# A change to a kernel

A Trainium2 kernel in Tile for eight cores. Each change is traced through the code before it is run; then its result is given, and at the end why.

## The inputs

From the reference program:

~~~python
kernel_name = 'mk_seq_preln_d1_jaxref_r4_f66671'
~~~

The reference program's inputs, by name, type and shape, before any split over the cores:

~~~text
L0_attn_x: bfloat16 [2, 2048, 256]
L0_attn_Wq: bfloat16 [256, 256]
L0_attn_bq: bfloat16 [256]
L0_attn_Wk: bfloat16 [256, 256]
L0_attn_bk: bfloat16 [256]
L0_attn_Wv: bfloat16 [256, 256]
L0_attn_bv: bfloat16 [256]
L0_attn_Wo: bfloat16 [256, 256]
L0_attn_bo: bfloat16 [256]
L0_ffn_w_gate: bfloat16 [704, 256]
L0_ffn_w_up: bfloat16 [704, 256]
L0_ffn_w_down: bfloat16 [256, 704]
~~~

## The kernel

This version passes the check below.

~~~python
import math
import numpy as np
import ml_dtypes
import concourse.bass as bass
import concourse.tile as tile
from concourse import mybir
from concourse.libnrt import get_dma_mask_from_physical, logical_to_physical_core_id
BF = mybir.dt.bfloat16
F32 = mybir.dt.float32
I32 = mybir.dt.int32
I16 = mybir.dt.int16
OP = mybir.AluOpType
AF = mybir.ActivationFunctionType
AX = mybir.AxisListType
POOL = mybir.EngineType.Pool
T = 2048
D = 256
NB = 4
GROUP8 = [list(range(8))]
NoSync = mybir.DependencyInfo(mybir.DependencyClass.NoSync, mybir.DependencyReason.DATA)
def input_shard_spec():
    return {
        "L0_attn_x": ("core_a", None, None),
        "L0_attn_Wq": (("core_b", "hbm"), None),
        "L0_attn_Wk": (("core_b", "hbm"), None),
        "L0_attn_Wv": (("core_b", "hbm"), None),
        "L0_attn_bq": (("core_b", "hbm"),),
        "L0_attn_bk": (("core_b", "hbm"),),
        "L0_ffn_w_gate": (("core_a", "core_b", "hbm"), None),
        "L0_ffn_w_up": (("core_a", "core_b", "hbm"), None),
        "L0_ffn_w_down": (("core_a", "core_b", "hbm"), None),
    }
def _consts():
    bf = ml_dtypes.bfloat16
    ident = np.eye(128, dtype=np.float32)
    perm = np.zeros((128, 128), np.float32)
    fold = np.zeros((128, 128), np.float32)
    for h in range(4):
        for r in range(16):
            perm[h * 16 + r, 32 * h + r] = 1.0
            if r < 8:
                perm[h * 16 + r + 8, 32 * h + 16 + r] = -1.0
            else:
                perm[h * 16 + r - 8, 32 * h + 16 + r] = 1.0
            fold[32 * h + r, 32 * h + r] = 1.0
            fold[32 * h + 16 + r, 32 * h + r] = 1.0
    aug = np.zeros((128, 128), np.float32)
    hsel = np.zeros((128, 128), np.float32)
    for h in range(4):
        aug[32 * h : 32 * h + 32, 32 * h + 16] = -1.125
        hsel[16 * h : 16 * h + 16, 32 * h : 32 * h + 32] = 1.0 / 16
    kk, qq = np.meshgrid(np.arange(128), np.arange(128), indexing="ij")
    neg = np.where(kk > qq, -1e30, 0.0)
    tri = np.where(kk > qq, 0.0, 1.0)
    cb = np.concatenate([ident, perm, fold, aug, neg, tri, hsel], axis=1).astype(bf)
    pos = np.arange(1, T + 1, dtype=np.float64)
    theta = 2500.0 ** (-2.0 * np.arange(8) / 16)
    rope = np.zeros((128, T), np.float64)
    for h in range(4):
        for r in range(16):
            rope[32 * h + r] = np.cos(pos * theta[r % 8])
            rope[32 * h + 16 + r] = np.sin(pos * theta[r % 8])
    cf = np.zeros((128, 6), np.float32)
    cf[16::32, 0] = 1.0
    cf[:, 1] = -0.5
    for h in range(4):
        cf[32 * h : 32 * h + 32, 2 + h % 2] = 1.0
    cf[:, 4] = 1.0 - cf[:, 0]
    first = np.concatenate([cb, cf.view(np.uint16).view(bf), rope[:, 0:512].astype(bf)], axis=1)
    grow = np.ones((128, 2, 512))
    for w in range(2):
        grow[16::32, w, :] = np.minimum(np.sqrt(2 * np.log(pos[:512])) / 3.7, 1.0)
        grow[:, w, :] *= cf[:, 2 + w : 3 + w]
    return np.ascontiguousarray(first).view(np.float32), rope[:, 512:].astype(bf), grow.astype(bf)
class _Counted:
    def __init__(self, eng, kind):
        self._eng, self._kind, self.ns = eng, kind, 0.0
    def take(self):
        ns, self.ns = self.ns, 0.0
        return ns
    def __getattr__(self, name):
        fn = getattr(self._eng, name)
        def call(*args, **kw):
            o = kw.get("out", args[0] if args else None)
            src = kw.get("in_", kw.get("in0", kw.get("rhs", o)))
            n = src.free_size() if self._kind == "pe" else max(o.free_size(), src.free_size())
            if self._kind == "pe":
                self.ns += 0.52 * (128 if name == "transpose" else n) + 5
            else:
                psum = src.space == bass.MemoryType.PSUM
                rate = 1.05
                if name == "tensor_copy" and src.dtype == BF:
                    rate = 0.52
                elif name in ("tensor_scalar", "scalar_tensor_tensor") and psum:
                    rate = 1.16
                elif name in ("tensor_scalar", "tensor_single_scalar") and src.dtype != F32:
                    rate = 0.4
                elif name == "tensor_tensor" and src.dtype == BF and kw["in1"].dtype == BF:
                    rate = 0.52 if kw["in1"].ndim == 3 and kw["in1"].shape[1] != n // 16 else 0.8
                self.ns += 68 + rate * n
            return fn(*args, **kw)
        return call
DV = 0
AHEAD = 2000
class _Thread:
    def __init__(self, gen, ready=0.0):
        self.gen, self.ready = gen, ready
def kernel(tc, ins, outs):
    nc = tc.nc
    V = _Counted(nc.vector, "dve")
    PE = _Counted(nc.tensor, "pe")
    out = outs[0]
    x = ins["L0_attn_x"]
    cb_np, rope_np, grow_np = _consts()
    cb_d = nc.inline_tensor(cb_np, name="cb")
    rope_d = nc.inline_tensor(rope_np, name="rope")
    grow_d = nc.inline_tensor(grow_np, name="grow")
    pid = nc.sync.partition_id()
    tok0 = (pid & 3) * 128
    with (
        tc.sbuf_pool(name="const", bufs=1) as cp,
        tc.sbuf_pool(name="work", bufs=2) as wp,
        tc.sbuf_pool(name="pp", bufs=6) as pp,
        tc.psum_pool(name="psS", bufs=2) as psS,
        tc.psum_pool(name="psO", bufs=1) as psO,
        tc.psum_pool(name="psM", bufs=3) as psM,
    ):
        cb_t = cp.tile([128, 710], F32, name="cb_s")
        cb = cb_t[:].bitcast(BF)
        grow = cp.tile([128, 2, 512], BF, name="grow_s")
        rope_t = cp.tile([128, T - 512], BF, name="rope_s")
        xt = [cp.tile([128, 4, D], BF, name=f"xt{j}") for j in range(NB)]
        xres = cp.tile([128, NB, D], BF, name="xres")
        wnat = cp.tile([64, 3, D], BF, name="wnat")
        bvc = cp.tile([128, 2], BF, name="bvc")
        bo2 = cp.tile([128, D], F32, name="bo2")
        bcol = cp.tile([64, 2], BF, name="bcol")
        bo_r = cp.tile([128, D], BF, name="bo_r")
        xrb = cp.tile([128, NB, D], F32, name="xrb")
        wo_n = cp.tile([128, 2, 256], BF, name="wo_n")
        wt = cp.tile([128, 688], BF, name="wt")
        vx = [cp.tile([128, 4, 4, 32], BF, name=f"vx{j}") for j in range(NB)]
        qT = [[cp.tile([128, 512], BF, name=f"qT{j}{w}") for w in range(2)] for j in range(NB)]
        kT = [cp.tile([128, 512], BF, name=f"kT{j}") for j in range(NB)]
        yall = [cp.tile([128, D], BF, name=f"yall{j}") for j in range(NB)]
        oall = [cp.tile([128, 8, D], BF, name=f"oall{j}") for j in range(NB)]
        wall = cp.tile([128, 8, 608], BF, name="wall")
        piece = cp.tile([128, 608], BF, name="piece")
        rlok = cp.tile([128, NB, 2, 16], BF, name="rlok")
        ones = cp.tile([128, 16], BF, name="ones")
        fsend = cp.tile([16, 1], F32, name="fsend")
        frecv = cp.tile([16, 8], F32, name="frecv")
        ident = cb[:, 0:128]
        perm = cb[0:64, 128:256]
        fold = cb[:, 256:384]
        augpat = cb[:, 384:512]
        hsel = cb[0:64, 768:896]
        neg = cb[:, 512:640]
        tri = cb[:, 640:768]
        cf = cb_t[:, 448:454]
        kaug, nhalf, notaug = cf[:, 0:1], cf[:, 1:2], cf[:, 4:5]
        hmask = [cf[:, 2:3], cf[:, 3:4]]
        def rope(j):
            return cb[:, 908:1420] if j == 0 else rope_t[:, j * 512 - 512 : j * 512]
        def xblk(j):
            return x[0, j * 512 : (j + 1) * 512, :].rearrange("(t p) f -> p t f", p=128)
        warm = wp.tile([128, 1], F32, name="warm")
        nc.vector.memset(warm[:], 0.0)
        nc.gpsimd.memset(ones[:], 1.0)
        wz = cp.tile([128, 512], BF, name="wz")
        nc.vector.memset(wz[:], 0.0)
        nc.scalar.activation(out=warm[:], in_=warm[:], func=AF.Exp)
        nc.sync.dma_start(out=xt[0][:], in_=xblk(0))
        nc.sync.dma_start(out=cb_t[:], in_=cb_d[:])
        for i, n in enumerate(("q", "k")):
            nc.gpsimd.dma_start(
                out=bcol[:, i : i + 1], in_=ins[f"L0_attn_b{n}"][:].rearrange("(p o) -> p o", o=1)
            )
        for i, n in ((1, "k"), (0, "q"), (2, "v")):
            nc.sync.dma_start(out=wnat[:, i, :], in_=ins[f"L0_attn_W{n}"][:, :])
        nc.sync.dma_start(out=xt[1][:], in_=xblk(1))
        nc.sync.dma_start(out=grow[:], in_=grow_d[:])
        nc.gpsimd.dma_start(out=bvc[:], in_=ins["L0_attn_bv"][:].rearrange("(k p) -> p k", k=2))
        for j in range(NB):
            (nc.gpsimd if j else nc.vector).memset(vx[j][:], 1.0)
        nc.vector.memset(wt[64:128, 0:512], 0.0)
        nc.sync.dma_start(out=wt[0:88, 0:256], in_=ins["L0_ffn_w_gate"][:, :])
        nc.sync.dma_start(out=wt[0:88, 256:512], in_=ins["L0_ffn_w_up"][:, :])
        nc.sync.dma_start(
            out=wt[:, 512:688], in_=ins["L0_ffn_w_down"][:, :].rearrange("r (c k) -> (r c) k", c=4)
        )
        nc.sync.dma_start(out=rope_t[:], in_=rope_d[:])
        nc.sync.dma_start(out=xt[2][:], in_=xblk(2))
        nc.sync.dma_start(
            out=wo_n[:], in_=ins["L0_attn_Wo"][:, :].rearrange("(a p) f -> p a f", p=128)
        )
        nc.sync.dma_start(out=xt[3][:], in_=xblk(3))
        nc.sync.dma_start(
            out=bo_r[:], in_=ins["L0_attn_bo"][:].rearrange("(o p) -> o p", o=1).to_broadcast([128, D])
        )
        for j in range(NB):
            nc.sync.dma_start(out=xres[:, j, :], in_=x[0, bass.ds(tok0 + j * 512, 128), :])
        with tc.collective(
            replica_groups=GROUP8,
            shared_outs=[wall[:], frecv[:], *[t[:] for t in yall], *[t[:] for t in oall]],
            sems=2 + 2 * NB,
        ) as cc:
            wsem, ysem, osem = cc.sems[0], cc.sems[1 : 1 + NB], cc.sems[1 + NB : 1 + 2 * NB]
            fsem = cc.sems[1 + 2 * NB]
            obank = {}
            olist = {}
            pend = []
            def stats(src, n, tag):
                st = wp.tile([128, n, 6], F32, name=f"st{tag}")
                mv = wp.tile([128, n, 2], F32, name=f"mv{tag}")
                for t in range(n):
                    V.bn_stats(out=st[:, t, :], in_=src[:, t, :])
                for t in range(n):
                    V.bn_aggr(out=mv[:, t, :], in_=st[:, t, :])
                return mv
            def rstd(mv, n, tag):
                ve = wp.tile([128, n], F32, name=f"ve{tag}")
                nc.gpsimd.tensor_scalar(
                    out=ve[:], in0=mv[:, :, 1], scalar1=1e-5, scalar2=1.0, op0=OP.add, op1=OP.mult
                )
                rs = wp.tile([128, n], F32, name=f"rs{tag}")
                nc.gpsimd.tensor_tensor(out=rs[:], in0=ve[:], in1=nhalf.to_broadcast([128, n]), op=OP.pow)
                return rs
            def normed(src, mv, rs, n, xh):
                for t in range(n):
                    V.tensor_scalar(
                        out=xh[:, t, :], in0=src[:, t, :], scalar1=mv[:, t, 0:1], scalar2=rs[:, t : t + 1],
                        op0=OP.subtract, op1=OP.mult,
                    )
            wqk = cp.tile([128, 2, 2, 128], BF, name="wqk")
            wv = cp.tile([128, 2, 64], BF, name="wv")
            bext = cp.tile([128, 3], F32, name="bext")
            augm = cp.tile([128, 128], BF, name="augm")
            def proj_weights():
                p1 = psM.tile([128, 2, 2, 128], F32, name="m")
                for i in range(2):
                    for kt in range(2):
                        PE.matmul(
                            p1[:, i, kt, :], lhsT=wnat[:, i, kt * 128 : kt * 128 + 128], rhs=perm,
                            start=True, stop=True,
                        )
                nc.scalar.copy(out=wqk[:], in_=p1[:])
                p2 = psM.tile([128, 2, 64], F32, name="m")
                for kt in range(2):
                    PE.matmul(
                        p2[:, kt, :], lhsT=wnat[:, 2, kt * 128 : kt * 128 + 128],
                        rhs=ident[0:64, 0:64], start=True, stop=True,
                    )
                nc.scalar.copy(out=wv[:], in_=p2[:])
                l1 = wp.tile([64, 1], F32, name="l1")
                V.tensor_reduce(
                    out=l1[:], in_=wnat[:, 1, :], axis=AX.X, op=OP.add, apply_absolute_value=True
                )
                ab = wp.tile([64, 1], F32, name="ab")
                V.tensor_reduce(
                    out=ab[:], in_=bcol[:, 1:2], axis=AX.X, op=OP.max, apply_absolute_value=True
                )
                ksz = wp.tile([64, 1], BF, name="ksz")
                V.scalar_tensor_tensor(
                    out=ksz[:], in0=l1[:], scalar=1.2533 / 16, in1=ab[:], op0=OP.mult, op1=OP.add
                )
                p3 = psM.tile([128, 3], F32, name="m")
                for i in range(2):
                    PE.matmul(
                        p3[:, i : i + 1], lhsT=perm, rhs=bcol[:, i : i + 1], start=True, stop=True
                    )
                PE.matmul(p3[:, 2:3], lhsT=hsel, rhs=ksz[:], start=True, stop=True)
                V.tensor_copy(out=bext[:], in_=p3[:])
                V.tensor_scalar(
                    out=augm[:], in0=augpat, scalar1=bext[:, 2:3], scalar2=None, op0=OP.mult
                )
            def project(j, act):
                mv = stats(xt[j], 4, "a")
                rs = rstd(mv, 4, "a")
                xh = wp.tile([128, 4, D], BF, name="xh")
                yield 1450
                normed(xt[j], mv, rs, 4, xh)
                yield
                if act:
                    xT = [wp.tile([128, 512], BF, name=f"xT{kt}") for kt in range(2)]
                else:
                    xT2 = wp.tile([128, 2, 512], BF, name="xT2")
                    xT = [xT2[:, 0, :], xT2[:, 1, :]]
                if act:
                    both = psS.tile([128, 2, 1024], BF, name="s")
                    pt = [both[:, 0, 0:512], both[:, 1, 0:512]]
                else:
                    both = psM.tile([128, 2, 512], BF, name="m")
                    pt = [both[:, 0, :], both[:, 1, :]]
                for t in range(4):
                    for kt in range(2):
                        PE.transpose(
                            pt[kt][:, t * 128 : t * 128 + 128], xh[:, t, kt * 128 : kt * 128 + 128], ident
                        )
                if act:
                    nc.scalar.copy(out=xT[0][:], in_=pt[0])
                    V.tensor_copy(out=xT[1][:], in_=pt[1])
                else:
                    V.tensor_copy(out=xT2[:], in_=both[:])
                yield
                trs = {}
                for i in (1, 0):
                    pq = psM.tile([128, 512], F32, name="m")
                    for kt in range(2):
                        PE.matmul(pq[:], lhsT=wqk[:, i, kt, :], rhs=xT[kt][:], start=(kt == 0), stop=(kt == 1))
                    trs[i] = wp.tile([128, 512], BF, name=f"tr{i}")
                    V.scalar_tensor_tensor(
                        out=trs[i][:], in0=pq[:], scalar=bext[:, i : i + 1],
                        in1=rope(j), op0=OP.add, op1=OP.mult,
                    )
                    if i == 1 or not act:
                        yield
                pf = psM.tile([128, 512], F32, name="m")
                PE.matmul(pf[:], lhsT=fold, rhs=trs[1][:], start=True, stop=True)
                if act:
                    nc.scalar.activation(out=kT[j][:], in_=pf[:], func=AF.Identity, bias=kaug)
                else:
                    V.tensor_scalar(out=kT[j][:], in0=pf[:], scalar1=kaug, scalar2=None, op0=OP.add)
                yield
                pf = psM.tile([128, 512], F32, name="m")
                qa = wp.tile([128, 512], BF, name="qa")
                V.tensor_single_scalar(
                    out=qa[:].bitcast(I16), in_=trs[0][:].bitcast(I16), scalar=0x7FFF, op=OP.bitwise_and
                )
                PE.matmul(pf[:], lhsT=fold, rhs=trs[0][:], start=True, stop=False)
                PE.matmul(pf[:], lhsT=augm[:], rhs=qa[:], start=False, stop=True)
                if j == 0:
                    for w in range(2):
                        V.tensor_tensor(out=qT[j][w][:], in0=pf[:], in1=grow[:, w, :], op=OP.mult)
                else:
                    qf = wp.tile([128, 512], BF, name="qf")
                    if act:
                        nc.scalar.copy(out=qf[:], in_=pf[:])
                    else:
                        V.tensor_copy(out=qf[:], in_=pf[:])
                    for w in range(2):
                        (nc.gpsimd if w or not act else V).tensor_scalar(
                            out=qT[j][w][:], in0=qf[:], scalar1=hmask[w], scalar2=0.0, op0=OP.mult, op1=OP.add
                        )
                yield
                pv = psM.tile([128, 4, 64], F32, name="m")
                for t in range(4):
                    for kt in range(2):
                        PE.matmul(
                            pv[:, t, :], lhsT=xT[kt][:, t * 128 : t * 128 + 128], rhs=wv[:, kt, :],
                            start=(kt == 0), stop=(kt == 1),
                        )
                pv = pv[:].rearrange("p t (h d) -> p t h d", h=4)
                if act:
                    nc.scalar.copy(out=vx[j][:, :, :, 0:16], in_=pv)
                else:
                    V.tensor_copy(out=vx[j][:, :, :, 0:16], in_=pv)
                projected.add(j)
                yield
            def scores(j, kt, p, additive=False):
                q0 = max(0, (kt - 4 * j) * 128)
                s = psS.tile([128, 2, 512], F32, name="s")
                for hh in range(2):
                    r = 64 * hh
                    PE.matmul(
                        s[:, hh, q0:512],
                        lhsT=kT[kt // 4][r : r + 64, (kt % 4) * 128 : (kt % 4) * 128 + 128],
                        rhs=qT[j][p][r : r + 64, q0:512], start=True, stop=(kt < 4 * j or not additive), tile_position=(r, 0),
                        skip_group_check=True,
                    )
                if kt >= 4 * j and additive:
                    for hh in range(2):
                        PE.matmul(
                            s[:, hh, q0 : q0 + 128], lhsT=ident, rhs=neg, start=False, stop=True,
                            skip_group_check=True,
                        )
                pr = pp.tile([128, 2, 512], BF, name="p")
                def exp():
                    nc.scalar.activation(out=pr[:, :, q0:512], in_=s[:, :, q0:512], func=AF.Exp, scale=0.25)
                    if kt >= 4 * j and not additive:
                        (nc.gpsimd if j == 2 and p == 0 else nc.vector).tensor_tensor(
                            out=pr[:, :, q0 : q0 + 128], in0=pr[:, :, q0 : q0 + 128],
                            in1=tri.unsqueeze(1).to_broadcast([128, 2, 128]), op=OP.mult,
                        )
                return pr, exp
            def av(send=None):
                j, kt, prs = pend.pop(0)
                q0 = max(0, (kt - 4 * j) * 128)
                last = kt == 4 * j + 3
                if kt == 0:
                    obank[j] = psO.tile([128, 512], F32, name="o")
                o = obank[j]
                lead = None
                for h in (1, 3, 0, 2):
                    mm = PE.matmul(
                        o[32 * h : 32 * h + 32, q0:512], lhsT=vx[kt // 4][:, kt % 4, h, :],
                        rhs=prs[h % 2][0][:, h // 2, q0:512], start=(kt == 0), stop=last,
                        tile_position=(0, 32 * h), skip_group_check=True,
                    )
                    if h in (0, 2):
                        tc.add_manual_dep(mm.ins, lead, NoSync, reason="the four column tiles run together")
                    lead = mm.ins.name
                if last:
                    for _ in ynorm(j, send):
                        pass
            def ynorm(j, send=None):
                with tc.high_priority():
                    yield from ynorm_body(j, send)
            def ynorm_body(j, send):
                o = obank[j]
                oT = wp.tile([128, 512], BF, name="oT")
                if j == NB - 1:
                    nc.scalar.copy(out=oT[:, 0:256], in_=o[:, 0:256])
                    V.tensor_copy(out=oT[:, 256:512], in_=o[:, 256:512])
                else:
                    V.tensor_copy(out=oT[:], in_=o[:])
                yield
                po = psO.tile([128, 4, 256], BF, name="o")
                for qt in range(4):
                    PE.transpose(po[:, qt, 0:128], oT[:, qt * 128 : qt * 128 + 128], ident)
                of = po[:, :, 0:128].rearrange("p a (h d) -> p a h d", d=32)
                rl = wp.tile([128, 16], F32, name="rl")
                lc = wp.tile([128, 16], F32, name="lc")
                V.tensor_scalar(
                    out=lc[:].rearrange("p (a h) -> p a h", a=4), in0=of[:, :, :, 16], scalar1=1e-30, scalar2=1e30, op0=OP.max, op1=OP.min
                )
                V.reciprocal(out=rl[:], in_=lc[:])
                y = wp.tile([128, 4, 64], BF, name="y")
                V.tensor_tensor(
                    out=y[:].rearrange("p a (h d) -> p a h d", d=16), in0=of[:, :, :, 0:16],
                    in1=rl[:].rearrange("p (a h) -> p a h", a=4).unsqueeze(3).to_broadcast([128, 4, 4, 16]),
                    op=OP.mult,
                )
                (send or send_y)(j, y)
                ysent.add(j)
                if send is None:
                    nc.gpsimd.tensor_scalar(
                        out=rlok[:, j, 0, :], in0=lc[:], scalar1=1e-28, scalar2=None, op0=OP.is_ge
                    )
                    nc.gpsimd.tensor_scalar(
                        out=rlok[:, j, 1, :], in0=lc[:], scalar1=1e29, scalar2=None, op0=OP.is_le
                    )
                yield
            def share_flag():
                pk = psM.tile([16, NB * 32], F32, name="m")
                PE.matmul(
                    pk[:], lhsT=ones[:], rhs=rlok[:].rearrange("p j c r -> p (j c r)"), start=True, stop=True
                )
                junk = wp.tile([16, NB * 32], F32, name="junk")
                nc.scalar.activation(out=junk[:], in_=pk[:], func=AF.Copy, accum_out=fsend[:])
                inc = cc.remote_dma_broadcast_einops(
                    frecv[:].unsqueeze(2), fsend[:], remote_sem=fsem, repeat="R p f -> S p R f"
                )
                cc.wait_inc(fsem, inc, acquire=[frecv[:]])
                yield
            def read_flag():
                tot = wp.tile([16, 1], F32, name="tot")
                nc.scalar.activation(out=junk8[:], in_=frecv[:], func=AF.Copy, accum_out=tot[:])
                bad = cp.tile([16, 1], I32, name="bad")
                nc.gpsimd.tensor_scalar(
                    out=bad[:], in0=tot[:], scalar1=8.0 * 128 * NB * 32, scalar2=None, op0=OP.is_lt
                )
                return nc.values_load(bad[0:1, 0:1], min_val=0, max_val=1)
            def targets(arm, ranks):
                res = []
                for r in ranks:
                    phys = logical_to_physical_core_id(arm.logical - arm.logical % 8 + r, arm.node_id_4)
                    res.append((phys % 8, get_dma_mask_from_physical(int(arm) % 128, phys)))
                return res
            def send_y(j, y):
                for arm in tc.SwitchCoreId([POOL], n=128):
                    me = arm.logical % 8
                    b, g = me // 4, me % 4
                    tr = []
                    for s, (pnc, _) in enumerate(targets(arm, [4 * b + s for s in range(4)])):
                        tr.append(
                            bass.RemoteDMATransfer(
                                dma_engine_mask=0xF << (4 * ((s - g) % 4)),
                                src=y[:, s, :],
                                dst=bass.Dst(
                                    yall[j][:, g * 64 : g * 64 + 64], rid=arm.pa.rid, pnc=pnc, write_sem=ysem[j].sem
                                ),
                            )
                        )
                    cc.remote_dma_fused(tr)
                cc.wait_inc(ysem[j], 16, acquire=[yall[j][:]])
            def send_o(j):
                ot = olist[j]
                for arm in tc.SwitchCoreId([POOL, mybir.EngineType.SP], n=128):
                    me = arm.logical % 8
                    ((pnc, mask),) = targets(arm, [0])
                    cc.remote_dma(
                        oall[j][:, me, :], ot[:], remote_sem=osem[j], pid=pnc, routing_id=arm.pa.rid,
                        dma_engine_mask=mask,
                    )
                    if me == 0:
                        total = 0
                        for r in range(8):
                            pr = logical_to_physical_core_id(arm.logical + r, arm.node_id_4)
                            total += bin(get_dma_mask_from_physical(pr, int(arm) % 128)).count("1")
                        cc.wait_inc(osem[j], total, acquire=[oall[j][:]])
                        for b in range(2):
                            nc.sync.dma_start(
                                out=out[b, j * 512 : j * 512 + 512, :].rearrange("(g p) f -> p g f", g=4),
                                in_=oall[j][:, 4 * b : 4 * b + 4, :],
                            )
            def quant_exact(src, nb, dst):
                v = src.rearrange("p (n e) -> p n e", e=16)
                am = wp.tile([128, nb], F32, name="wam")
                V.tensor_reduce(out=am[:], in_=v, axis=AX.X, op=OP.max, apply_absolute_value=True)
                yield
                sc = wp.tile([128, nb], F32, name="wsc")
                V.tensor_scalar(
                    out=sc[:], in0=am[:], scalar1=1.0 / 6, scalar2=1e-12, op0=OP.mult, op1=OP.max
                )
                inv = wp.tile([128, nb], F32, name="winv")
                V.reciprocal(out=inv[:], in_=sc[:])
                V.tensor_scalar(
                    out=inv[:], in0=inv[:], scalar1=1.0 - 2.0**-22, scalar2=None, op0=OP.mult
                )
                xn = wp.tile([128, nb, 16], F32, name="wxn")
                nc.gpsimd.tensor_tensor(
                    out=xn[:], in0=v, in1=inv[:].unsqueeze(2).to_broadcast([128, nb, 16]), op=OP.mult
                )
                yield 1600
                ex = wp.tile([128, nb, 16], F32, name="wex")
                V.tensor_single_scalar(
                    out=ex[:].bitcast(I32), in_=xn[:].bitcast(I32), scalar=0x7F800000, op=OP.bitwise_and
                )
                yield DV
                V.tensor_scalar(
                    out=ex[:], in0=ex[:], scalar1=1.0, scalar2=1.5 * 2.0**22, op0=OP.max, op1=OP.mult
                )
                yield
                nc.gpsimd.tensor_tensor(out=xn[:], in0=xn[:], in1=ex[:], op=OP.add)
                yield 1600
                nc.gpsimd.tensor_tensor(out=xn[:], in0=xn[:], in1=ex[:], op=OP.subtract)
                yield 1600
                mark[0] = nc.gpsimd.tensor_tensor(
                    out=dst.rearrange("p (n e) -> p n e", e=16), in0=xn[:],
                    in1=sc[:].unsqueeze(2).to_broadcast([128, nb, 16]), op=OP.mult,
                )
                yield 1600
            def quant(src, nb, dst, tag):
                v = src.rearrange("p (n e) -> p n e", e=16)
                am = wp.tile([128, nb], F32, name=f"am{tag}")
                V.tensor_reduce(out=am[:], in_=v, axis=AX.X, op=OP.max, apply_absolute_value=True)
                yield DV
                sc = wp.tile([128, nb], BF, name=f"sc{tag}")
                V.tensor_scalar(
                    out=sc[:], in0=am[:], scalar1=1.0 / 6, scalar2=1e-12, op0=OP.mult, op1=OP.max
                )
                inv = wp.tile([128, nb], BF, name=f"inv{tag}")
                yield DV
                with nc.allow_low_precision(reason="the block scale multiplies bf16 data"):
                    V.reciprocal(out=inv[:], in_=sc[:])
                yield DV
                xn = wp.tile([128, nb, 16], BF, name=f"xn{tag}")
                V.tensor_tensor(
                    out=xn[:], in0=v, in1=inv[:].unsqueeze(2).to_broadcast([128, nb, 16]), op=OP.mult
                )
                yield DV
                ex = wp.tile([128, nb, 16], BF, name=f"ex{tag}")
                V.tensor_single_scalar(
                    out=ex[:].bitcast(I16), in_=xn[:].bitcast(I16), scalar=0x7F80, op=OP.bitwise_and
                )
                yield DV
                V.tensor_scalar(
                    out=ex[:], in0=ex[:], scalar1=1.0, scalar2=96.0, op0=OP.max, op1=OP.mult
                )
                yield DV
                V.tensor_tensor(out=xn[:], in0=xn[:], in1=ex[:], op=OP.add)
                yield DV
                V.tensor_tensor(out=xn[:], in0=xn[:], in1=ex[:], op=OP.subtract)
                yield DV
                V.tensor_tensor(
                    out=dst.rearrange("p (n e) -> p n e", e=16), in0=xn[:],
                    in1=sc[:].unsqueeze(2).to_broadcast([128, nb, 16]), op=OP.mult,
                )
            def ffn_weights():
                wq = cp.tile([128, 688], BF, name="wq")
                yield from quant_exact(wt[:], 43, wq[:])
                yield
                pt = psM.tile([128, 4, 128], BF, name="m")
                for i in range(4):
                    PE.transpose(pt[:, i, 0:88], wq[0:88, i * 128 : i * 128 + 128], ident[0:88, 0:88])
                V.tensor_copy(
                    out=piece[:, 0:352].rearrange("p (i o) -> p i o", i=4), in_=pt[:, :, 0:88]
                )
                yield
                pd = psM.tile([128, 2, 128], BF, name="m")
                for hf in range(2):
                    PE.transpose(pd[0:88, hf, :], wq[:, 512 + hf * 88 : 600 + hf * 88], ident)
                nc.gpsimd.memset(piece[64:128, 352:608], 0.0)
                for hf in range(2):
                    V.tensor_copy(
                        out=piece[0:88, 352 + hf * 128 : 480 + hf * 128].rearrange("p (c r) -> p c r", c=4),
                        in_=pd[0:88, hf, :].rearrange("p (r c) -> p c r", c=4),
                    )
                inc = cc.remote_dma_broadcast_einops(
                    wall[:], piece[:], remote_sem=wsem, repeat="R p f -> S p R f"
                )
                cc.wait_inc(wsem, inc, acquire=[wall[:]])
                yield
            woT = cp.tile([128, 2, D], BF, name="woT")
            def wo_prep():
                po = psM.tile([128, 2, 2, 128], BF, name="m")
                for kt in range(2):
                    for a in range(2):
                        PE.transpose(po[:, kt, a, :], wo_n[:, a, kt * 128 : kt * 128 + 128], ident)
                V.tensor_copy(out=woT[:].rearrange("p k (a o) -> p k a o", a=2), in_=po[:])
                pb = psM.tile([128, D], F32, name="m")
                for kt in range(2):
                    PE.matmul(
                        pb[:], lhsT=bvc[:, kt : kt + 1].to_broadcast([128, 128]), rhs=woT[:, kt, :],
                        start=(kt == 0), stop=(kt == 1),
                    )
                V.tensor_tensor(out=bo2[:], in0=pb[:], in1=bo_r[:], op=OP.add)
                while mark[0] is None:
                    yield 500
                with tc.issue_after(mark[0].ins):
                    nc.gpsimd.tensor_tensor(
                        out=xrb[:], in0=xres[:], in1=bo2[:].unsqueeze(1).to_broadcast([128, NB, D]), op=OP.add
                )
                yield
            def evac2(dst, src, both):
                if both:
                    nc.scalar.copy(out=dst[:, 0, :], in_=src[:, 0, :])
                    V.tensor_copy(out=dst[:, 1, :], in_=src[:, 1, :])
                else:
                    V.tensor_copy(out=dst[:], in_=src[:])
            def ffn(j, yj=None, act=False, send=None):
                yj = yall[j] if yj is None else yj
                while j not in ysent or len(live) > 1:
                    yield 300
                live.add(j)
                yield 2500 if not act else 0
                py = psM.tile([128, 2, 128], BF, name="m")
                for kt in range(2):
                    PE.transpose(py[:, kt, :], yj[:, kt * 128 : kt * 128 + 128], ident)
                yT = wp.tile([128, 2, 128], BF, name="yT")
                evac2(yT, py, act)
                yield
                po = psM.tile([128, D], F32, name="m")
                for kt in range(2):
                    PE.matmul(po[:], lhsT=yT[:, kt, :], rhs=woT[:, kt, :], start=(kt == 0), stop=(kt == 1))
                x1 = wp.tile([128, 1, D], F32, name="x1")
                V.tensor_tensor(out=x1[:, 0, :], in0=po[:], in1=xrb[:, j, :], op=OP.add)
                x2 = wp.tile([128, 1, D], BF, name="x2")
                mv = stats(x1, 1, "b")
                rs = rstd(mv, 1, "b")
                yield 1000
                normed(x1, mv, rs, 1, x2)
                x2q = wp.tile([128, D], BF, name="x2q")
                yield from quant(x2[:, 0, :], 16, x2q[:], "x")
                yield
                pt = psM.tile([128, 2, 128], BF, name="m")
                for kt in range(2):
                    PE.transpose(pt[:, kt, :], x2q[:, kt * 128 : kt * 128 + 128], ident)
                x2T = wp.tile([128, 2, 128], BF, name="x2T")
                evac2(x2T, pt, act)
                yield
                h = wp.tile([128, 704], BF, name="h")
                while "gu" in held:
                    yield 300
                held.add("gu")
                for hf in range(2):
                    gu = []
                    for w in range(2):
                        pg = psM.tile([128, 4, 88], F32, name="m")
                        for kt in range(2):
                            o0 = w * 176 + kt * 88
                            PE.matmul(
                                pg[:], lhsT=x2T[:, kt, :], rhs=wall[:, 4 * hf : 4 * hf + 4, o0 : o0 + 88],
                                start=(kt == 0), stop=(kt == 1),
                            )
                        gu.append(pg[:].rearrange("p r i -> p (r i)"))
                    if not act:
                        yield
                    th = wp.tile([128, 352], F32, name="th")
                    with tc.high_priority():
                        nc.scalar.activation(out=th[:], in_=gu[0], func=AF.Tanh, scale=0.5)
                    if not act:
                        yield 500
                    u1 = wp.tile([128, 352], F32, name="u1")
                    V.scalar_tensor_tensor(
                        out=u1[:], in0=th[:], scalar=1.0, in1=gu[1], op0=OP.add, op1=OP.mult
                    )
                    V.scalar_tensor_tensor(
                        out=h[:, hf * 352 : hf * 352 + 352], in0=u1[:], scalar=0.5, in1=gu[0],
                        op0=OP.mult, op1=OP.mult,
                    )
                    if not act:
                        yield
                held.discard("gu")
                hq = wp.tile([128, 704], BF, name="hq")
                yield from quant(h[:], 44, hq[:], "h")
                yield
                ph = psM.tile([128, 8, 128], BF, name="m")
                for r in range(8):
                    PE.transpose(ph[0:88, r, :], hq[:, r * 88 : r * 88 + 88], ident)
                hT = wp.tile([88, 8, 128], BF, name="hT")
                if act:
                    nc.scalar.copy(out=hT[:, 0:3, :], in_=ph[0:88, 0:3, :])
                    V.tensor_copy(out=hT[:, 3:8, :], in_=ph[0:88, 3:8, :])
                else:
                    V.tensor_copy(out=hT[:], in_=ph[0:88, :, :])
                yield
                pd = psM.tile([128, 8, 32], F32, name="m")
                for t in range(8):
                    c, hf = t // 2, t % 2
                    o0 = 352 + hf * 128 + c * 32
                    PE.matmul(
                        pd[:], lhsT=hT[:, t, :], rhs=wall[0:88, :, o0 : o0 + 32], start=(t == 0), stop=(t == 7)
                    )
                ot = wp.tile([128, D], BF, name=f"ot{j}")
                V.tensor_tensor(
                    out=ot[:], in0=x1[:, 0, :], in1=pd[:].rearrange("p r o -> p (r o)"), op=OP.add
                )
                olist[j] = ot
                (send or send_o)(j)
                live.discard(j)
                yield
            junk8 = cp.tile([16, 8], F32, name="junk8")
            ysent, live, projected = set(), set(), set()
            mark = [None]
            clk = {"now": 0.0, "pe": 0.0, "dve": 0.0}
            held = set()
            urgent = []
            queue = []
            def allowed(th):
                return th.ready <= clk["now"] + AHEAD and max(clk["dve"], clk["pe"]) <= clk["now"] + AHEAD
            def advance(th):
                V.take(), PE.take()
                try:
                    extra = next(th.gen) or 0
                except StopIteration:
                    (urgent if th in urgent else queue).remove(th)
                    return
                pe, dve = PE.take(), V.take()
                t = max(clk["now"], th.ready)
                if pe:
                    clk["pe"] = t = max(clk["pe"], t) + pe + 60
                if dve:
                    clk["dve"] = t = max(clk["dve"], t) + dve
                th.ready = t + max(extra, 0) + 100
            def step():
                for lst in (urgent, queue):
                    for th in lst:
                        if allowed(th):
                            advance(th)
                            return True
                return False
            def drain(threads):
                while any(t in urgent or t in queue for t in threads):
                    drain1()
            def drain1():
                if not step():
                    clk["now"] += 100
            def start(gen):
                th = _Thread(gen, clk["now"])
                queue.append(th)
                return th
            def attention(j):
                for kt in range(4 * j + 4):
                    prs = []
                    for p in range(2):
                        with tc.high_priority():
                            prs.append(scores(j, kt, p))
                            prs[-1][1]()
                            if p == 1:
                                if pend:
                                    av()
                                pend.append((j, kt, prs))
                        PE.take()
                        n = 512 - max(0, (kt - 4 * j) * 128)
                        clk["pe"] = max(clk["pe"], clk["now"]) + 0.9 * n + 50
                        clk["now"] += 51 + 0.833 * 2 * n
                        while step():
                            pass
            def chain(*gens):
                for g in gens:
                    yield from g
            def warm_pe(n):
                wm = psM.tile([128, 512], F32, name="m")
                for _ in range(n):
                    nc.tensor.matmul(wm[:], lhsT=wz[:, 0:128], rhs=wz[:], start=True, stop=True)
            eng = mybir.EngineType
            with tc.manual_schedule(engines={eng.SP}):
                p0, p1 = start(project(0, True)), start(chain(*[project(j, j == 1) for j in range(1, NB)]))
                with tc.manual_schedule(engines={eng.DVE, eng.Pool, eng.PE, eng.Activation}):
                    w = start(ffn_weights())
                    advance(p0)
                    warm_pe(8)
                    proj_weights()
                    advance(p0)
                    warm_pe(5)
                    for th in (w, p0, w, p0, p1, p0, w, p0, w, p1, p0, p1):
                        advance(th)
                clk.update(now=0.0, pe=0.0, dve=0.0)
                p0.ready, p1.ready = 0.0, 0.0
                queue.remove(w)
                queue.insert(0, w)
                start(wo_prep())
                attention(0)
                while 1 not in projected:
                    drain1()
                f = [start(ffn(j)) for j in range(3)]
                attention(1)
                while 2 not in projected:
                    drain1()
                attention(2)
                drain([p1])
                attention(3)
                with tc.high_priority():
                    av()
                drain(urgent[:])
                f.append(start(ffn(3, act=True)))
                f.append(start(share_flag()))
                drain(f)
                flag = read_flag()
        def shift_by_max():
            ct = cp.tile([128, 4, 128], BF, name="ct")
            nc.vector.memset(ct[:], 0.0)
            for j in range(NB):
                for w in range(2):
                    nc.vector.tensor_scalar(
                        out=qT[j][w][:], in0=qT[j][w][:], scalar1=notaug, scalar2=None, op0=OP.mult
                    )
                for t in range(4):
                    mx = wp.tile([128, 4, NB], F32, name="mx")
                    for h in range(4):
                        r = 64 * (h // 2)
                        for jj in range(j + 1):
                            nk = 512 if jj < j else 128 * t + 128
                            s = psM.tile([128, 512], F32, name="m")
                            nc.tensor.matmul(
                                s[:, 0:nk], lhsT=qT[j][h % 2][r : r + 64, t * 128 : t * 128 + 128],
                                rhs=kT[jj][r : r + 64, 0:nk], start=True, stop=(jj < j), tile_position=(r, 0),
                                skip_group_check=True,
                            )
                            if jj == j:
                                nc.tensor.matmul(
                                    s[:, nk - 128 : nk], lhsT=neg, rhs=ident, start=False, stop=True,
                                    skip_group_check=True,
                                )
                            nc.vector.tensor_reduce(
                                out=mx[:, h, jj : jj + 1], in_=s[:, 0:nk], axis=AX.X, op=OP.max
                            )
                    m4 = wp.tile([128, 4], F32, name="m4")
                    nc.vector.tensor_reduce(out=m4[:], in_=mx[:, :, 0 : j + 1], axis=AX.X, op=OP.max)
                    nc.vector.tensor_scalar(
                        out=ct[:, t, 16::32], in0=m4[:], scalar1=-1.0, scalar2=None, op0=OP.mult
                    )
                pc = psM.tile([128, 512], BF, name="m")
                for t in range(4):
                    nc.tensor.transpose(pc[:, t * 128 : t * 128 + 128], ct[:, t, :], ident)
                for w in range(2):
                    row = wp.tile([128, 512], F32, name="row")
                    nc.vector.tensor_scalar(
                        out=row[:], in0=pc[:], scalar1=hmask[w], scalar2=None, op0=OP.mult
                    )
                    nc.vector.tensor_tensor(out=qT[j][w][:], in0=qT[j][w][:], in1=row[:], op=OP.add)
        def all_to_all_cores(every, mine):
            with tc.collective(replica_groups=GROUP8, shared_outs=[every[:]], sems=1) as c2:
                inc = c2.remote_dma_broadcast_einops(
                    every[:], mine[:], remote_sem=c2.sems[0], repeat="R p f -> S p R f"
                )
                c2.wait_inc(c2.sems[0], inc, acquire=[every[:]])
        def again():
            ysl = cp.tile([128, NB * 4 * 64], BF, name="ysl")
            yev = cp.tile([128, 8, NB * 4 * 64], BF, name="yev")
            osl = cp.tile([128, NB * D], BF, name="osl")
            oev = cp.tile([128, 8, NB * D], BF, name="oev")
            shift_by_max()
            def keep_y(j, y):
                nc.vector.tensor_copy(
                    out=ysl[:, j * 256 : j * 256 + 256].rearrange("p (a f) -> p a f", a=4), in_=y[:]
                )
            def keep_o(j):
                nc.vector.tensor_copy(out=osl[:, j * D : j * D + D], in_=olist[j][:])
            pend.clear()
            for j in range(NB):
                for kt in range(4 * j + 4):
                    prs = [scores(j, kt, p, True) for p in range(2)]
                    for pr in prs:
                        pr[1]()
                    pend.append((j, kt, prs))
                    av(keep_y)
            all_to_all_cores(yev, ysl)
            me = nc.vector.partition_id()
            yv = yev[:].rearrange("p (b g) (n f) -> p b g n f", b=2, f=64)
            for j in range(NB):
                yj = wp.tile([128, 4, 64], BF, name="yj")
                nc.vector.tensor_copy(
                    out=yj[:],
                    in_=yv[:, bass.ds((me >> 2) & 1, 1), :, bass.ds((me & 3) + 4 * j, 1), :].rearrange(
                        "p b g n f -> p (b g n) f"
                    ),
                )
                for _ in ffn(j, yj[:].rearrange("p g f -> p (g f)"), False, keep_o):
                    pass
            all_to_all_cores(oev, osl)
            for b in range(2):
                for g in range(4):
                    nc.sync.dma_start(
                        out=out[b].rearrange("(j g p) f -> g p j f", g=4, p=128)[g],
                        in_=oev[:, 4 * b + g, :].rearrange("p (j f) -> p j f", f=D),
                    )
        with tc.If(flag != 0):
            again()
~~~

## The check

Each version is built for the chip and then run in the instruction-level simulator with its race detector on. The run must end, and the outputs must be finite and agree with the reference within bounds. A version can fail by a data race, a semaphore race, a deadlock, NaN or inf, wrong values, a read of memory that it has not written, or a refusal by the build. The simulator fills memory that was never written with NaN and refuses most reads of bytes that still belong to an earlier tile. Tile gives a tile its slot at its first write; tiles of one tag take their slots in the order in which the code first writes them, while other ready work may be reordered; a deadlock over slots is found when the kernel is built.

## Change 1, to the kernel above

~~~diff
--- before.py
+++ after.py
@@ -275,7 +275,14 @@
                     out=augm[:], in0=augpat, scalar1=bext[:, 2:3], scalar2=None, op0=OP.mult
                 )
             def project(j, act):
-                mv = stats(xt[j], 4, "a")
+                st = wp.tile([128, 4, 6], F32, name="sta")
+                mv = wp.tile([128, 4, 2], F32, name="mva")
+                for t in range(4):
+                    V.bn_stats(out=st[:, t, :], in_=xt[j][:, t, :])
+                    if t == 1:
+                        yield
+                for t in range(4):
+                    V.bn_aggr(out=mv[:, t, :], in_=st[:, t, :])
                 rs = rstd(mv, 4, "a")
                 xh = wp.tile([128, 4, D], BF, name="xh")
                 yield 1450
@@ -286,7 +293,7 @@
                 else:
                     xT2 = wp.tile([128, 2, 512], BF, name="xT2")
                     xT = [xT2[:, 0, :], xT2[:, 1, :]]
-                if act:
+                if j == 0:
                     both = psS.tile([128, 2, 1024], BF, name="s")
                     pt = [both[:, 0, 0:512], both[:, 1, 0:512]]
                 else:
@@ -601,6 +608,7 @@
                     wall[:], piece[:], remote_sem=wsem, repeat="R p f -> S p R f"
                 )
                 cc.wait_inc(wsem, inc, acquire=[wall[:]])
+                done.add("wall")
                 yield
             woT = cp.tile([128, 2, D], BF, name="woT")
             def wo_prep():
@@ -622,6 +630,7 @@
                     nc.gpsimd.tensor_tensor(
                         out=xrb[:], in0=xres[:], in1=bo2[:].unsqueeze(1).to_broadcast([128, NB, D]), op=OP.add
                 )
+                done.add("wo")
                 yield
             def evac2(dst, src, both):
                 if both:
@@ -631,7 +640,7 @@
                     V.tensor_copy(out=dst[:], in_=src[:])
             def ffn(j, yj=None, act=False, send=None):
                 yj = yall[j] if yj is None else yj
-                while j not in ysent or len(live) > 1:
+                while j not in ysent or "wo" not in done or len(live) > 1:
                     yield 300
                 live.add(j)
                 yield 2500 if not act else 0
@@ -661,7 +670,7 @@
                 evac2(x2T, pt, act)
                 yield
                 h = wp.tile([128, 704], BF, name="h")
-                while "gu" in held:
+                while "gu" in held or "wall" not in done:
                     yield 300
                 held.add("gu")
                 for hf in range(2):
@@ -722,7 +731,7 @@
                 live.discard(j)
                 yield
             junk8 = cp.tile([16, 8], F32, name="junk8")
-            ysent, live, projected = set(), set(), set()
+            ysent, live, projected, done = set(), set(), set(), set()
             mark = [None]
             clk = {"now": 0.0, "pe": 0.0, "dve": 0.0}
             held = set()
@@ -781,26 +790,33 @@
             def chain(*gens):
                 for g in gens:
                     yield from g
+            def high(gen):
+                while True:
+                    with tc.high_priority():
+                        try:
+                            v = next(gen)
+                        except StopIteration:
+                            return
+                    yield v
             def warm_pe(n):
                 wm = psM.tile([128, 512], F32, name="m")
                 for _ in range(n):
                     nc.tensor.matmul(wm[:], lhsT=wz[:, 0:128], rhs=wz[:], start=True, stop=True)
             eng = mybir.EngineType
             with tc.manual_schedule(engines={eng.SP}):
-                p0, p1 = start(project(0, True)), start(chain(*[project(j, j == 1) for j in range(1, NB)]))
+                p0, p1 = start(project(0, True)), start(chain(high(project(1, True)), project(2, False), project(3, False)))
                 with tc.manual_schedule(engines={eng.DVE, eng.Pool, eng.PE, eng.Activation}):
-                    w = start(ffn_weights())
+                    advance(p0)
                     advance(p0)
                     warm_pe(8)
                     proj_weights()
                     advance(p0)
                     warm_pe(5)
-                    for th in (w, p0, w, p0, p1, p0, w, p0, w, p1, p0, p1):
+                    for th in (p0, p1, p0, p0, p1, p0, p1, p0):
                         advance(th)
                 clk.update(now=0.0, pe=0.0, dve=0.0)
                 p0.ready, p1.ready = 0.0, 0.0
-                queue.remove(w)
-                queue.insert(0, w)
+                start(ffn_weights())
                 start(wo_prep())
                 attention(0)
                 while 1 not in projected:
~~~

### Trace

1. The hunks, in order.
- `project`: `stats(...)` is inlined with the same tags `sta` and `mva`, plus a bare `yield` after the second `bn_stats`.
- `if j == 0:` replaces `if act:`, so project(1) takes its transpose tile from psM tag `m` ([128,2,512] bf16) instead of psS tag `s`.
- `done.add("wall")` follows the wall broadcast, and `done.add("wo")` follows the `xrb` add.
- `ffn` gains two polling conditions on `done`.
- `done` is created beside `projected`.
- `high(gen)` is new, and project(1) runs inside it.
- The hand-ordered prologue loses all `w` advances. `ffn_weights` now starts after it, behind p0 and p1 in `queue`.

2. Does project(0) still finish before `attention(0)` reads qT[0], kT[0] and vx[0]? With `act` true its segments are: 1, two bn_stats; 2, the rest, aggregation and rstd (`yield 1450`); 3, normed; 4, transposes and copies; 5, pq for i=1; 6, pq for i=0 and kT; 7, qT; 8, pv, vx and `projected.add`.
The prologue advances p0 three times, and the list `(p0, p1, p0, p0, p1, p0, p1, p0)` holds p0 five times. That makes 3+5 = 8, so segment 8 is traced before `attention(0)`. p1 gets three, ending after normed. The eight segments are all there.

3. Are the weights ready for those segments? `proj_weights()` is traced after segment 2 and before segment 3. Segment 5 reads `wqk` and `bext`, segment 7 `augm`, segment 8 `wv`, all written earlier in the trace. `grow` and `cb_t` come from tracked DMAs. Closed.

4. Inner `manual_schedule` fixes the order on DVE, Pool, PE and Activation. Can an in-order queue wait on something behind it? The psM tiles run: wm (slot 0), p1 (1), p2 (2), p3 (0), second wm (1), pq of segment 5 (2), pq of segment 6 (0), pf (1), pf of segment 7 (2), pv (0).
Every reader is traced in the same segment as its tile, hence before the slot's next writer: `wqk` copy before the second wm, `wv` copy before segment 5, `bext` copy before segment 6. On DVE, p1's first two bn_stats come between p0's xT copy and p0's trs[1], its other two between p0's segments 6 and 7; they need only xt[1], whose SP DMA was queued earlier. On Pool, the rstd of p0 and then of p1 need only earlier DVE results and `cb_t`, whose SP DMA was queued earlier. No backward edge appears.

5. Do the new yield points disturb work tags? `sta` and `mva` have bufs=2. p0 writes the first `sta` in segments 1 and 2, p1 the second; project(2) starts only after project(1) ends, since both sit in one `chain`. `mv` is declared before the yield but first written after it, and its readers, rstd and normed, follow. `xh`, `xT0`, `xT1`, `tr1` and `tr0` follow the same p0, p1, p2 order. All four columns of `st` are still written before `bn_aggr`.

6. psM tile for project(1): 2×512×2 = 2048 bytes, one bank. The old psS tile put `pt[0]` and `pt[1]` 2048 bytes apart, in two banks. Now `nc.scalar.copy(out=xT[0][:], in_=pt[0])` and `V.tensor_copy(out=xT[1][:], in_=pt[1])` read one bank from two engines. The Trainium skill's page on PSUM says even ScalarE read against VectorE read on one bank and quadrant raises a collision. Is anything ordering them? Both accesses are to one tile, and Tile's bank overlap tracking serializes any same-bank pair of two engines within a tensor. The two reads are therefore ordered, at the cost of time. Operands are legal: bf16 PSUM reads and a bf16 transpose output over even, contiguous runs. These bf16 transposes clear their bank's bits and overwrite without accumulating, so eight into one bank do no damage.

7. Slot pressure on tag `m`, three slots: which tiles live across a yield? In `project` each of `both`, pq, pf and pv is consumed in its own segment. In `ffn_weights`, pt and pd likewise; in `wo_prep`, po and pb likewise. Only the `gu` pair in a non-act ffn survives a yield, and `held` lets one thread hold it. Two slots held leaves one that always recycles. The new use of `m` by project(1) is consumed at once and adds no long holder. psS loses a user, so scores alternate freely.

8. `high(gen)`: the `with` closes before `yield v`, so priority does not leak into other threads. `StopIteration` is caught inside and returns; `1450` still passes through. Can raised priority overtake a slot order? Tiles of one tag are first written in code order, so project(1) cannot take a slot ahead of an earlier tile; the earlier ones need nothing from project(1).

9. Moving `ffn_weights` later: who reads its results under those names? `wall` is read in ffn's gate, up and down matmuls, and `mark[0]` in wo_prep. wo_prep polls `while mark[0] is None`. An ffn reaching gu tests `"wall" not in done`, set after `cc.wait_inc(wsem, inc, acquire=[wall[:]])`, so the reads are traced after the acquire. `woT` and `xrb` are written before `done.add("wo")`, and ffn tests that before its first read. A read of stale memory by tracing too early is shut out.

10. Can these polls spin forever? The ffn_weights thread sits before ffn in `queue`, depends on no flag and holds nothing. wo_prep needs only `mark[0]`, which that thread sets. A polling thread raises its own `ready` by 400 until beyond `now + AHEAD`, so `while step()` ends, and `drain1` then moves the clock. An ffn waiting for wall has not yet added `gu`. ffn(0..2) may fill `live` to two, and each finishes once wall is done. `drain(f)` terminates.

11. Remote traffic order: the wall broadcast may now be traced after send_y(0). wsem and ysem[j] are different semaphores with unchanged counts, and every core runs one trace, so each core sends before its matching wait in the same order. No crossed wait arises.

12. In `again()`, `done` already holds both names because `drain(f)` could not have ended otherwise; `ysent` holds every j and `live` is empty. The loops fall through.

13. Weighing: arithmetic is unchanged and no new buffer appears. The riskiest new access is the two-engine read of one psM bank in project(1), closed by Tile's same-bank serialization. The late wall read is closed by the `done` tests. The residual doubt is an unseen scheduler interaction of high priority inside the manual block. The forecast is that the check is passed.

Verdict before the run: it passes the check (chance of passing: 87 in 100).

### Result

The version passed the check.

## Why change 1 passed

A near version read memory that it had not written, or went out of bounds:

~~~text
concourse.bass_interp.WorkerFailure: Worker process crashed during simulation: 1 (exit code 1), 2 (exit code 1), 3 (exit code 1), 4 (exit code 1), 5 (exit code 1), 6 (exit code 1), 8 (exit code 1)
Worker 1 raised RuntimeError: Attempt to read data for sbuf tensor xrb_127 (id: 19) accessed memory that's uninitialized
(The other workers' errors are in this exception's `raised`, and on stderr.)
~~~

From that version to this one:

~~~diff
--- before.py
+++ after.py
@@ -609,4 +609,5 @@
                 )
                 cc.wait_inc(wsem, inc, acquire=[wall[:]])
+                done.add("wall")
                 yield
             woT = cp.tile([128, 2, D], BF, name="woT")
@@ -630,4 +631,5 @@
                         out=xrb[:], in0=xres[:], in1=bo2[:].unsqueeze(1).to_broadcast([128, NB, D]), op=OP.add
                 )
+                done.add("wo")
                 yield
             def evac2(dst, src, both):
@@ -639,5 +641,5 @@
             def ffn(j, yj=None, act=False, send=None):
                 yj = yall[j] if yj is None else yj
-                while j not in ysent or len(live) > 1:
+                while j not in ysent or "wo" not in done or len(live) > 1:
                     yield 300
                 live.add(j)
@@ -669,5 +671,5 @@
                 yield
                 h = wp.tile([128, 704], BF, name="h")
-                while "gu" in held:
+                while "gu" in held or "wall" not in done:
                     yield 300
                 held.add("gu")
@@ -730,5 +732,5 @@
                 yield
             junk8 = cp.tile([16, 8], F32, name="junk8")
-            ysent, live, projected = set(), set(), set()
+            ysent, live, projected, done = set(), set(), set(), set()
             mark = [None]
             clk = {"now": 0.0, "pe": 0.0, "dve": 0.0}
~~~

The change moves `ffn_weights` out of the hand-ordered prologue, after which it had stood at the front of `queue`, to an ordinary thread behind p0 and p1 in `queue`. Its late result feeds two things: `wall`, and `mark[0]`, for which `wo_prep` polls before it traces the `xrb` add. An `ffn` thread that asked only `j not in ysent or len(live) > 1` could then be traced up to `in1=xrb[:, j, :]` before that add existed in the trace. Tile orders a read only after writes already traced, so such a read waits for nothing.

That is what the near version shows: it differs from this one only by the `done` set, its two `add` calls and the two tests, and its run stops on a read of uninitialized `xrb_127`.

Here `"wo" not in done` keeps `ffn` polling until the `xrb` write is traced. `"wall" not in done` does the same for the gate, up and down matmuls, whose reads then follow `cc.wait_inc(wsem, inc, acquire=[wall[:]])`. That call only declares the count; the later reads of `wall` are what wait for it, so being traced after it is essential.

The trace in hindsight. The forecast was right. Step 9 decided it: both `done` tests put the reads of `xrb`, `woT` and `wall` after their writes in the trace. Step 13 ranked the one-bank read as the riskiest access; the near run points to `xrb` instead, which step 9 had closed. Recounting gives eight p0 segments, 3+5 advances, three p1 advances ending after normed, and a 2048-byte tile, all as stated. Two details, in steps 5 and 10, are wrong, and neither touches the outcome. In step 5, project(2) has `act` false and writes `xT2`, so `xT0` and `xT1` are written by project(0) and project(1) alone. In step 10, 400 holds for the polls in `ffn`; `wo_prep` polls with `yield 500` and so raises its `ready` by 600. The conclusions of the other steps hold. Step 13's doubt about priority inside the manual block was a guess about the builder; the pass settles it for this build. The Tile serialization cited in step 6 agrees with the clean race detector; on a chip it is not run.

To carry over. When a producer generator moves later in a cooperative trace order, check that each consumer polls a flag set after the producer's write is traced, for every buffer it reads, here `xrb` as well as `wall`.
